# A change to a kernel

A Trainium2 kernel in raw Bass. Each change is traced through the code before it is run; then its result is given, and at the end why.

## The inputs

From the reference program:

~~~python
kernel_name = 'mk_cond_resid_d2_seqx_r8_08b205'
~~~

The reference program's inputs, by name, type and shape:

~~~text
x: float32 [128, 32, 256]
cond_2048: float32 [128, 256]
L0_cond_W_emb: float32 [256, 512]
L0_cond_b_emb: float32 [512]
L0_cond_g_norm: float32 [256]
L0_cond_W_qkv: float32 [256, 768]
L0_cond_g_q: float32 [16]
L0_cond_g_k: float32 [16]
L0_cond_W_out: float32 [256, 256]
L1_cond_W_ih: float32 [256, 768]
L1_cond_W_hh: float32 [256, 768]
L1_cond_b_ih: float32 [768]
L1_cond_b_hh: float32 [768]
~~~

## The kernel

This version passes the check below. Parts that the changes do not touch are left out, as marked.

~~~python
from contextlib import ExitStack
import concourse.bass as bass
from concourse import mybir
F32 = mybir.dt.float32
F32R = mybir.dt.float32r
ALU = mybir.AluOpType
ACT = mybir.ActivationFunctionType
AX_X = mybir.AxisListType.X
P = 128
B, T, D = 128, 32, 256
HEADS, DH = 16, 16
KC = D // P
GB = P // T
NG = B // GB
HC = HEADS // KC
PB = 32
NB = P // PB
KEY_STRIPS = ((0, 1), (1, 2), (3, 1))
BANK = 512
VW = DH + 1
# ... lines 21 to 23 left out
LAG_QK = 3
PE_X2T, PE_V, PE_S, PE_PV, PE_QKT, PE_OUT, PE_XT, PE_QK = 11, 4, 7, 8, 5, 10, 2, 3
ACT_LN, ACT_V, ACT_X2T, ACT_QKT, ACT_EXP, ACT_SQX, ACT_SQK, ACT_OT, ACT_XN, ACT_XHAT = 1, 4, 11, 5, 7, 0, 3, 9, 2, 1
DVE_QKN, DVE_SS, DVE_OT, DVE_MAX, DVE_RCP, DVE_XMOD, DVE_RES, DVE_O, DVE_PT = 4, 3, 8, 6, 7, 1, 9, 7, 6
POOL_XN, POOL_KEYS, POOL_OT, POOL_XLO, POOL_NEWTON = 3, 6, 10, 3, 1
SP_V, SP_KEYS = 5, 6
UNROLL = 4
FIRST_INPUTS = 13
FIRST_NORMED = 4
FIRST_PAIR = 2
FIRST_LOOPED = 12
# ... lines 35 to 37 left out
):
    ctx = ExitStack()
    with ctx:
        def sb(name, shape, dt=F32):
            return ctx.enter_context(nc.sbuf_tensor(name, shape, dt))
        def bank(name):
            return ctx.enter_context(nc.psum_tensor(name, [P, BANK], F32))
        def sem(name):
            return ctx.enter_context(nc.semaphore(name))
        ident = sb("ident", [P, P])
        stage_w = sb("stage_w", [P, KC, 3 * D])
        stage_wo = sb("stage_wo", [P, KC, D])
        w_emb_sb = sb("w_emb_sb", [P, KC, 2 * D])
        w_hh_sb = sb("w_hh_sb", [P, KC, 3 * D])
        wqkv_hi = sb("wqkv_hi", [P, KC, 3 * D], F32R)
        wqkv_lo = sb("wqkv_lo", [P, KC, 3 * D], F32R)
# ... lines 54 to 56 left out
        wih_hi = sb("wih_hi", [P, KC, 3 * D], F32R)
        wih_lo = sb("wih_lo", [P, KC, 3 * D], F32R)
        vec_rows = sb("vec_rows", [8, P])
        vec_cols = sb("vec_cols", [P, 8])
        bemb = vec_cols[:, 0:4]
# ... lines 62 to 68 left out
        mod_scale = sb("mod_scale", [P, KC, NG, GB])
        mod_shift = sb("mod_shift", [P, KC, NG, GB])
        condT = sb("condT", [P, KC, B])
        h = sb("h", [P, 4, D])
        hT_hi = sb("hT_hi", [P, KC, B], F32R)
        hT_lo = sb("hT_lo", [P, KC, B], F32R)
        x2_rows = w_emb_sb[:, :, :].rearrange("p c (s d) -> p (c s) d", s=2)
# ... lines 76 to 84 stand in the diff
        xn_hi = sb("xn_hi", [P, 2, D], F32R)
        xn_lo = sb("xn_lo", [P, 2, D], F32R)
        NS = 2 * HEADS + 1
        square_qk = sb("square_qk", [P, 2 * HEADS, DH + 1])
        ss = sb("ss", [P, 2, NS])
        threes = sb("threes", [P, NS])
# ... lines 91 to 95 left out
        norm_first = sb("norm_first", [P, 7, FIRST_NORMED])
        qkn = sb("qkn", [P, 2, 2 * D])
        qkT = sb("qkT", [P, 2, 2 * D])
        KD, KM = 2 * 2 * 2 * D, 2 * 2 * D
# ... lines 100 to 106 stand in the diff
        probsT = sb("probsT", [P, 2, HEADS, T])
        inv_sum = sb("inv_sum", [P, 2, HEADS])
# ... lines 109 to 127 left out
        p_s = ctx.enter_context(nc.psum_tensor("bank3", [P, 2 * BANK], F32))
        p_o = bank("bank5")
        p_qk2 = ctx.enter_context(nc.psum_tensor("bank6", [P, 2 * BANK], F32))
        p_qk = [p_qk2[:, BANK * i:BANK * i + BANK] for i in range(2)]
        p_xT, p_w = p_xTw[:, 0:D], p_xTw[:, D:2 * D]
        p_x2T, p_v = p_vx2[:, 0:D], p_vx2[:, D:2 * D]
        s_tiles = [p_s[:, BANK * i:BANK * i + D] for i in range(2)]
        s_heads = p_s[:, :].rearrange("p (i f) -> p i f", i=2)[:, :, 0:D].rearrange("p i (h k) -> p i h k", k=T)
# ... lines 136 to 138 left out
        emb_loaded = sem("emb_loaded")
        vec_loaded = sem("vec_loaded")
# ... lines 141 to 148 stand in the diff
        condT_ready = sem("condT_ready")
        emb_ps = sem("emb_ps")
        vec_ps = sem("vec_ps")
        vec_cols_ready = sem("vec_cols_ready")
        vec_ready = sem("vec_ready")
        scale_ready = sem("scale_ready")
        mod_ready = sem("mod_ready")
        k_diag_clear = sem("k_diag_clear")
# ... lines 157 to 163 stand in the diff
        wo_sum = sem("wo_sum")
        wo_hi_ready = sem("wo_hi_ready")
        wo_ready = sem("wo_ready")
        wih_hi_ready = sem("wih_hi_ready")
        wih_ready = sem("wih_ready")
        whh_hi_ready = sem("whh_hi_ready")
# ... lines 170 to 181 stand in the diff
        rs0_ready = sem("rs0_ready")
        newton_step = sem("newton_step")
        rs_ready = sem("rs_ready")
# ... lines 185 to 188 left out
        xn_hi_ready = sem("xn_hi_ready")
        xn_lo_ready = sem("xn_lo_ready")
        qk_ps = sem("qk_ps")
        v_ps = sem("v_ps")
# ... lines 193 to 199 stand in the diff
        k_diag_ready = [sem("k_diag_ready0"), sem("k_diag_ready1")]
        scores_clear = sem("scores_clear")
# ... lines 202 to 215 left out
        x2_ready = sem("x2_ready")
# ... lines 217 to 239 left out
        def group(base, u, lag, count=NG):
            g = base + (u - lag)
            if isinstance(g, int) and not 0 <= g < count:
                return None
            return g
        def later(g, n):
# ... lines 246 to 251 stand in the diff
            with eng.Fori(FIRST_LOOPED // UNROLL, NG // UNROLL) as q:
                for u in range(UNROLL):
                    body(q * UNROLL, u)
            for i in range(NG, last + 1):
                body(i - i % UNROLL, i % UNROLL)
        def turn_is(base, u, number):
            return isinstance(base, int) and base + u == number
# ... lines 259 to 265 left out
        rz_banks = [p.rearrange("p (c f) -> p c f", c=KC)[:, :, 0:2 * P] for p in (p_qk2[:, :], p_s[:, :])]
# ... lines 267 to 286 left out
        def _(sp):
# ... lines 288 to 300 left out
            load_x(FIRST_PAIR, 4, x_loaded[0])
            sp.wait_ge(qk_loaded[0], 16)
            sp.wait_ge(qk_loaded[1], 16)
            sp.dma_start(stage_w[:, :, 2 * D:3 * D], qkv_chunks[:, :, 2 * D:3 * D]).then_inc(wv_loaded, 16)
            load_x(4, 8, x_loaded[1])
            sp.dma_start(stage_wo[:, :, :], w_out.rearrange("(c p) n -> p c n", p=P)).then_inc(wo_loaded, 16)
            for i in range(2, FIRST_SPREAD):
# ... lines 308 to 318 stand in the diff
                sp.wait_ge(k_masked_ready, g + 1)
                for i, (first, count) in enumerate(KEY_STRIPS):
                    rows = slice(PB * first, PB * (first + count))
                    sp.dma_start(k_diag[rows, slot, i % 2, :, :, :].rearrange("p r j k -> p (r j k)"),
                                 k_masked[rows, slot, :, :].rearrange("p r f -> p (r f)"))\
                      .then_inc(k_diag_ready[slot], 16)
            def body(base, u):
                g = group(base, u, SP_KEYS)
                if g is not None:
# ... lines 328 to 334 stand in the diff
            for stored in x2_stored:
                sp.wait_ge(stored, 16 * (NG // 4))
            def load_rows(t, s):
                sp.dma_start(x2_rows[:, s, :], out[:, t, :]).then_inc(x2_loaded[s], 16)
            def store_rows(t, s):
                sp.wait_ge(y_ready, t + 1)
                sp.dma_start(out[:, t, :], x2_rows[:, s, :]).then_inc(out_done[s], 16)
            def rows(q, s):
# ... lines 343 to 361 left out
        def _(pool):
# ... lines 363 to 377 left out
            def shift(g, slot):
                pool.wait_ge(xmod_ready, g + 1)
                if isinstance(g, int) and g == 0:
                    pool.wait_ge(mod_ready, 1)
                if later(g, 2):
                    pool.wait_ge(xn_lo_ready, g - 1)
                pool.tensor_tensor(xn[:, slot, :].rearrange("p (c b t) -> p c b t", c=KC, b=GB),
# ... lines 385 to 390 stand in the diff
                    pool.wait_ge(w_ps, o - 1)
                pool.tensor_tensor(oT_lo[:, slot, :].rearrange("p (c b t) -> p b c t", c=KC, b=GB),
                                   oT[:, slot, :].rearrange("p (b c t) -> p b c t", c=KC, b=GB),
                                   oT_hi[:, slot, :].bitcast(F32).rearrange("p (c b t) -> p b c t", c=KC, b=GB),
                                   ALU.subtract).then_inc(oT_lo_ready, 1)
            def input_low_part(g, slot):
                pool.wait_ge(xn_hi_ready, g + 1)
                if later(g, 2):
                    pool.wait_ge(v_ps, g - 1)
                pool.tensor_tensor(xn_lo[:, slot, :], xn[:, slot, :], xn_hi[:, slot, :].bitcast(F32),
                                   ALU.subtract).then_inc(xn_lo_ready, 1)
            def newton(n, nslot):
                lo, hi = norm_columns(n)
# ... lines 404 to 414 stand in the diff
                if g is not None:
                    shift(g, (u - POOL_XN) % 2)
# ... lines 417 to 445 stand in the diff
                pool.tensor_tensor(wqkv_lo[:, k, cols], w_hh_sb[:, k, cols], wqkv_hi[:, k, cols].bitcast(F32),
                                   ALU.subtract).then_inc(whh_lo_ready, 1)
            pool.memset(threes[:, :], 3.0).then_inc(threes_ready, 1)
            pool.memset(square_qk[:, :, DH:DH + 1], 4.0 * RMS_EPS).then_inc(eps_ready, 1)
            pool.memset(v_rows[:, :, :, DH:VW], 1.0).then_inc(ones_ready, 1)
# ... lines 451 to 467 stand in the diff
                pool.tensor_copy(pair_hi[:, slot, :, :], x2T_pair(u)).then_inc(pair_hi_ready, 1)
            def low_pair(u, slot):
                pool.wait_ge(pair_hi_ready, u + 1)
                pool.sem_inc(pair_high_seen, 1)
                pool.tensor_tensor(pair_lo[:, slot, :, :], x2T_pair(u), pair_hi[:, slot, :, :].bitcast(F32),
                                   ALU.subtract).then_inc(pair_lo_ready, 1)
# ... lines 474 to 496 left out
        def _(act):
# ... lines 498 to 503 left out
            def first_squares(lo, hi):
                for n in range(lo, hi):
                    if n >= 1:
                        act.wait_ge(ssx_ready, n)
                    act.activation(square_x[:, :], x_in[:, n, :], ACT.Square, scale=SUM_SCALE_X,
                                   accum_out=norm_first[:, 0, n:n + 1]).then_inc(ssx_ready, 1)
            act.wait_ge(x_first_loaded, 16)
            act.wait_ge(eps_ready, 1)
            first_squares(0, FIRST_PAIR)
            act.wait_ge(ssx_ready, FIRST_PAIR)
            act.activation(norm_first[:, 2, 0:FIRST_PAIR], norm_first[:, 0, 0:FIRST_PAIR], ACT.Ln)\
               .then_inc(first_norm, 1)
# ... lines 516 to 530 stand in the diff
                act.wait_ge(ln_ready, LAG_QK)
                act.activation(norm_first[:, 3, second], norm_first[:, 2, second], ACT.Exp, scale=-0.5)\
                   .then_inc(rs0_ready, LAG_QK)
            def value_weights():
                act.wait_ge(wv_loaded, 16)
                act.copy(wqkv_hi[:, :, 2 * D:3 * D], stage_w[:, :, 2 * D:3 * D]).then_inc(wv_hi_ready, 1)
            def load_gate_weights(i):
                if i < KC:
# ... lines 539 to 562 stand in the diff
                act.wait_ge(ssqk_ready, n - LAG_QK + 1)
                if hi == NS:
# ... lines 565 to 567 left out
                act.activation(rs0[:, nslot, lo:hi], ln_ms[:, nslot, lo:hi], ACT.Exp,
                               scale=-0.5).then_inc(rs0_ready, 1)
            def values(v, slot):
# ... lines 571 to 578 stand in the diff
                act.copy(x2T[:, :].rearrange("p (c t g b) -> p c t g b", c=KC, t=T, b=GB)[:, :, :, d, :],
                         p_x2T.rearrange("p (c b t) -> p c t b", c=KC, b=GB)).then_inc(x2T_ready, 1)
            out_groups = out.rearrange("(g b) t d -> (b t) g d", b=GB)
            def store_results(o, slot):
                act.wait_ge(x2_ready, o + 1)
# ... lines 584 to 594 left out
            def input_squares(n, nslot):
                if isinstance(n, int):
                    if n % 4 == 0:
                        act.wait_ge(x_loaded[n // 4], 16)
                    if n == FIRST_LOOPED - 1:
# ... lines 600 to 606 stand in the diff
            def query_key_squares(g, slot):
                act.wait_ge(qk_ps, g + 1)
                if isinstance(g, int) and g == 0:
                    act.wait_ge(eps_ready, 2)
                act.activation(square_qk[:, :, 0:DH], p_qk[slot][:, :].rearrange("p (h d) -> p h d", d=DH), ACT.Square,
                               scale=SUM_SCALE_QK).then_inc(sq_ready, 1)
            def attention_high_part(g, slot):
# ... lines 614 to 616 left out
                act.copy(oT_hi[:, slot, :].rearrange("p (c b t) -> p b c t", c=KC, b=GB),
                         oT[:, slot, :].rearrange("p (b c t) -> p b c t", c=KC, b=GB)).then_inc(oT_hi_ready, 1)
            def input_high_part(m, slot):
                act.wait_ge(xn_ready, m + 1)
                if later(m, 2):
                    act.wait_ge(v_ps, m - 1)
                act.copy(xn_hi[:, slot, :], xn[:, slot, :]).then_inc(xn_hi_ready, 1)
            def scaled_input(n, slot):
# ... lines 625 to 632 stand in the diff
                act.activation(xhat[:, slot, :], x_in[:, n, 0:D], ACT.Copy,
                               scale=norm_first[:, 6, n:n + 1] if first else rs[:, slot, NS - 1:NS])\
                   .then_inc(xhat_ready, 1)
            def body(base, u):
                n = norm_item(base, u, ACT_LN)
                if n is not None:
# ... lines 639 to 652 stand in the diff
                g = group(base, u, ACT_EXP)
                if g is not None:
                    exponentials(g, (u - ACT_EXP) % 2)
                n = group(base, u, ACT_SQX)
                if n is not None and later(n, FIRST_NORMED):
# ... lines 658 to 662 left out
                if g is not None:
                    attention_high_part(g, (u - ACT_OT) % 2)
                m = group(base, u, ACT_XN)
                if m is not None:
                    input_high_part(m, (u - ACT_XN) % 2)
                n = group(base, u, ACT_XHAT)
# ... lines 669 to 689 stand in the diff
            pipeline(act, body, NG - 1 + ACT_X2T)
            act.wait_ge(x2T_ready, NG)
            def split_pair(u, slot):
                act.copy(pair_hi[:, slot, :, :], x2T_pair(u)).then_inc(pair_hi_ready, 1)
# ... lines 694 to 724 left out
        def _(dve):
# ... lines 726 to 733 left out
            first = [norm_first[:, i, 0:FIRST_PAIR] for i in range(7)]
# ... lines 735 to 742 left out
            def modulation():
                dve.wait_ge(vec_cols_ready, 1)
                dve.tensor_scalar(bemb1[:, :], bemb[:, 0:KC], 1.0, None, ALU.add).then_inc(vec_ready, 1)
                dve.wait_ge(emb_ps, 1)
                dve.wait_ge(vec_ready, 1)
                for c in range(KC):
                    last = dve.tensor_scalar(mod_scale[:, c, :, :].rearrange("p g b -> p (g b)"),
# ... lines 750 to 771 stand in the diff
                dve.tensor_tensor(wqkv_lo[:, :, 2 * D:3 * D], stage_w[:, :, 2 * D:3 * D],
                                  wqkv_hi[:, :, 2 * D:3 * D].bitcast(F32), ALU.subtract).then_inc(wv_ready, 1)
            def output_weights():
                dve.wait_ge(wo_loaded, 16)
                dve.wait_ge(ident_ready, 1)
                for c in range(KC):
                    last = dve.tensor_tensor(stage_wo[:, c, c * P:c * P + P], stage_wo[:, c, c * P:c * P + P],
# ... lines 779 to 781 left out
                dve.tensor_copy(wo_hi[:, :, :], stage_wo[:, :, :]).then_inc(wo_hi_ready, 1)
                dve.wait_ge(wo_hi_ready, 1)
                dve.tensor_tensor(wo_lo[:, :, :], stage_wo[:, :, :], wo_hi[:, :, :].bitcast(F32),
                                  ALU.subtract).then_inc(wo_ready, 1)
            def first_state():
                for c in range(KC):
# ... lines 788 to 799 stand in the diff
                                  p_qk[slot][:, :].rearrange("p (h d) -> p h d", d=DH),
                                  rs[:, nslot, 0:2 * HEADS].unsqueeze(2).broadcast_to([P, 2 * HEADS, DH]),
                                  ALU.mult).then_inc(qkn_ready, 1)
            def sums_of_squares(g, nslot):
                dve.wait_ge(sq_ready, g + 1)
                dve.tensor_reduce(ss[:, nslot, 0:2 * HEADS], square_qk[:, :, :],
# ... lines 806 to 854 left out
            def body(base, u):
# ... lines 856 to 872 left out
                if g is not None:
                    modulated(g, (u - DVE_XMOD) % 2)
# ... lines 875 to 885 stand in the diff
                g = group(base, u, DVE_PT)
                if g is not None:
                    probs_transposed(g, (u - DVE_PT) % 2)
# ... lines 889 to 896 stand in the diff
            pipeline(dve, body, NG - 1 + DVE_RES)
            dve.wait_ge(pair_hi_ready, 1)
            dve.tensor_tensor(pair_lo[:, 0, :, :], x2T_pair(0), pair_hi[:, 0, :, :].bitcast(F32),
                              ALU.subtract).then_inc(pair_lo_ready, 1)
            def step(base, s):
# ... lines 902 to 904 left out
                last = isinstance(t, int) and t == T - 1
                def cols(c):
# ... lines 907 to 954 left out
        def _(pe):
            def products(dst, hi, lo, whi, wlo, start=True):
                terms = [(a[c], w[c]) for c in range(KC) for a, w in ((hi, whi), (hi, wlo), (lo, whi))]
                for i, (a, w) in enumerate(terms):
                    last = pe.matmul(dst, a, w, start=start and i == 0, stop=i == len(terms) - 1,
                                     skip_group_check=True)
                return last
            def keep_busy(tile, count):
# ... lines 963 to 984 stand in the diff
            def gate_columns(weights, k, block):
                if block == "n":
                    return weights[:, k, 2 * D:3 * D]
                return weights[:, k, 0:2 * D].rearrange("p (g c a) -> p c g a", g=2, c=KC)[:, block]
            def add_product(dst, moved, weights, k, block):
                if block != "n":
                    dst = dst.rearrange("p (g a) -> p g a", g=2)
                return pe.matmul(dst, moved, gate_columns(weights, k, block), start=False, stop=True,
                                 skip_group_check=True)
# ... lines 994 to 1002 left out
            def input_term(e, pair_slot, block, k, term):
                part, weights = ((pair_hi, wih_hi), (pair_hi, wih_lo), (pair_lo, wih_hi))[term]
                return add_product(input_block(e, block), part[:, pair_slot, k, e * B:e * B + B], weights, k, block)
            def unread_products(tiles, count):
                for i in range(count):
                    dst = tiles[i % len(tiles)]
                    last = pe.matmul(dst, xn_hi[:, 1, 0:P], xn_lo[:, :, :].rearrange("p s f -> p (s f)")[:, 0:dst.shape[1]],
                                     start=True, stop=True)
                return last
            def clear_gates(e):
# ... lines 1013 to 1019 stand in the diff
                    for c in range(KC):
                        last = pe.matmul(p_qk[0][:, :], x_part[:, 0, c * P:c * P + P], w_part[:, c, 0:2 * D],
                                         start=i + c == 0, stop=i + c == len(terms), skip_group_check=True)
                last.then_inc(qk_ps, 1)
            def query_key_products(g, slot):
# ... lines 1025 to 1027 left out
                pe.wait_ge(xn_lo_ready, g + 1)
                if later(g, 2):
                    pe.wait_ge(qkn_ready, g - 1)
# ... lines 1031 to 1039 stand in the diff
                products(p_v, hi, lo, [wqkv_hi[:, c, 2 * D:3 * D] for c in range(KC)],
                         [wqkv_lo[:, c, 2 * D:3 * D] for c in range(KC)]).then_inc(v_ps, 1)
            def input_transposes(g, slot):
                pe.wait_ge(xhat_ready, g + 1)
                if later(g, 1):
                    pe.wait_ge(xmod_ready, g)
                for c in range(KC):
                    last = pe.transpose(p_xT[:, c * P:c * P + P], xhat[:, slot, c * P:c * P + P], ident[:, :])
                last.then_inc(xT_ps, 1)
            def result_transposes(d, slot):
# ... lines 1050 to 1053 left out
                for c in range(KC):
                    last = pe.transpose(p_x2T[:, c * P:c * P + P], x2[:, slot, c * P:c * P + P], ident[:, :])
                last.then_inc(x2T_ps, 1)
            def query_key_transposes(g, slot):
# ... lines 1058 to 1060 left out
                for m in range(2 * KC):
                    last = pe.transpose(p_qkT[:, m * P:m * P + P], qkn[:, slot, m * P:m * P + P], ident[:, :])
                last.then_inc(qkT_ps, 1)
            def scores(g, slot):
# ... lines 1065 to 1068 left out
                for c in range(KC):
                    for b in range(GB):
                        for i in range(2):
                            rows = slice(2 * PB * i, 2 * PB * i + 2 * PB)
                            last = pe.matmul(s_tiles[i][T * b:T * b + T, c * P:c * P + P]
                                             .rearrange("p (r n k) -> p n r k", r=2, k=T),
                                             qkT[rows, slot, c * P + T * b:c * P + T * b + T],
                                             k_diag[rows, slot, :, :, GB * c + b, :], start=True, stop=True)
# ... lines 1077 to 1083 stand in the diff
                    for j in range(4):
                        c, e = hq // 2, hq % 2
                        head = HC * c + 2 * j + e
                        column = HC * (j // 2) + NB * c + 2 * e + (0, 1, 1, 0)[j]
                        dst = p_o[32 * j:32 * j + 32, 0:GB * HEADS // 4 * VW]\
                            .rearrange("p (b n f) -> p b n f", b=GB, f=VW)[:, :, hq, :]
                        last = pe.matmul(dst, probsT[:, slot, column, :], v_diag[:, place, :, head, :],
# ... lines 1091 to 1103 left out
            def body(base, u):
# ... lines 1105 to 1127 left out
                if turn_is(base, u, PE_QK):
                    keep_busy(p_qk[1], 9)
# ... lines 1130 to 1132 left out
                if turn_is(base, u, NG - 1 + PE_QKT):
                    pe.wait_ge(qkn_ready, NG - 1)
# ... lines 1135 to 1168 stand in the diff
                        input_term(0, 0, block, k, term)
            pe.wait_ge(pair_lo_ready, 1)
            for block, done in zip(blocks, (rz_ps[0], n_ps, rz_ps[1])):
                for k in range(KC):
                    last = input_term(0, 0, block, k, 2)
                last.then_inc(done, 1)
            def step(base, s):
# ... lines 1176 to 1204 left out
                for k in range(KC):
                    state_high(e, 1, k)
                    last = state_low(e, 1, k)
# ... lines 1208 to 1223 left out
    for i, (shape, dtype) in enumerate(_OUTS):
# ... lines 1225 to 1229 left out
~~~

## The check

Each version is built for the chip and then run in the instruction-level simulator with its race detector on. The run must end, and the outputs must be finite and agree with the reference within bounds. A version can fail by a data race, a semaphore race, a deadlock, NaN or inf, wrong values, a read of memory that it has not written, or a refusal by the build. The simulator fills memory that was never written with NaN and refuses most reads of bytes that still belong to an earlier tile. The race detector takes semaphore waits and drains, with what follows from them, as order. Queue order serves between TensorE's matmuls and transposes, except in the row-tile case below; on another engine it does not order a compute instruction's write after an earlier compute instruction's read, whatever the distance. It also counts as data races, when nothing orders them, two engines on one PSUM bank and 32-partition quadrant, reads included; two matmuls from different row tiles of one tiling mode into one bank and quadrant; and two Pool instructions in which different Q7 cores both read or both write the same 16 partitions, the cores being counted from each operand's start partition. A wait on an engine's compute instruction covers its earlier compute instructions. Most reads of SBUF or PSUM bytes last written under another tensor's name are refused, padding included.

## Change 1, to the kernel above

~~~diff
--- before.py
+++ after.py
@@ -76,9 +76,10 @@
         cond_sb = h[:, 3, :]
         x_in = sb("x_in", [P, NG, D + 1])
         square_x = sb("square_x", [P, D + 1])
-        biases = x_in[:, 0:6, :].rearrange("p g d -> p (g d)")[:, 0:6 * D].rearrange("p (i f) -> p i f", i=2)
-        bias_n = biases[:, :, 2 * D:3 * D]
-        bias_rz = x_in[:, 6:8, :].rearrange("p g d -> p (g d)")[:, 0:2 * D].rearrange("p (c f) -> p c f", c=KC)
+        biases = sb("biases", [P, 2, 2 * D])
+        bias_n = biases[:, 1, :].rearrange("p (i f) -> p i f", i=2)
+        bias_sum = biases[:, 0, :].rearrange("p (g c a) -> p c g a", g=2, c=KC)
+        bias_other = stage_wo[:, :, :].rearrange("p c f -> p (c f)")
         xhat = sb("xhat", [P, 2, D])
         xmod = sb("xmod", [P, 2, D])
         xn = sb("xn", [P, 2, D])
@@ -100,7 +101,7 @@
         operands = sb("operands", [P, 14 * D])
         k_diag = operands[:, 0:KD].rearrange("p (s n r j k) -> p s n r j k", s=2, n=2, r=2, k=T)
         k_masked = operands[:, KD:KD + KM].rearrange("p (s r f) -> p s r f", s=2, r=2)
-        v_rows = sb("v_rows", [P, 2, HEADS, VW])
+        v_rows = sb("v_rows", [P, 4, HEADS, VW])
         v_diag = sb("v_diag", [P, 4, GB, HEADS, VW])
         row_max = sb("row_max", [P, 2, HEADS])
         logits = sb("logits", [P, 2, HEADS * T])
@@ -141,8 +142,8 @@
         qk_loaded = [sem(f"qk_loaded{c}") for c in range(KC)]
         wv_loaded = sem("wv_loaded")
         wo_loaded = sem("wo_loaded")
-        ih_loaded = sem("ih_loaded")
-        hh_loaded = sem("hh_loaded")
+        ih_loaded = [sem(f"ih_loaded{c}") for c in range(KC)]
+        hh_loaded = [sem(f"hh_loaded{c}") for c in range(KC)]
         ident_zero = sem("ident_zero")
         ident_ready = sem("ident_ready")
         condT_ps = sem("condT_ps")
@@ -157,7 +158,7 @@
         parity_step = sem("parity_step")
         ones_ready = sem("ones_ready")
         eps_ready = sem("eps_ready")
-        wqk_hi_ready = sem("wqk_hi_ready")
+        wqk_hi_ready = [sem(f"wqk_hi_ready{c}") for c in range(KC)]
         wqk_ready = sem("wqk_ready")
         wv_hi_ready = sem("wv_hi_ready")
         wv_ready = sem("wv_ready")
@@ -170,12 +171,13 @@
         whh_lo_ready = sem("whh_lo_ready")
         bias_ready = sem("bias_ready")
         gates_clear = [sem(f"gates_clear{e}") for e in range(2)]
-        bias_loaded = sem("bias_loaded")
+        bias_loaded = [(sem(f"bias_loaded{i}"), 16) for i in range(4)]
         rz_set = sem("rz_set")
         n_set = sem("n_set")
         threes_ready = sem("threes_ready")
         first_ss = sem("first_ss")
         first_norm = sem("first_norm")
+        second_norm = sem("second_norm")
         ssx_ready = sem("ssx_ready")
         ssqk_ready = sem("ssqk_ready")
         ln_ready = sem("ln_ready")
@@ -193,7 +195,7 @@
         sq_ready = sem("sq_ready")
         qkn_ready = sem("qkn_ready")
         v_ready = sem("v_ready")
-        v_diag_ready = [sem("v_diag_ready0"), sem("v_diag_ready1")]
+        v_diag_ready = [sem(f"v_diag_ready{i}") for i in range(4)]
         qkT_ps = sem("qkT_ps")
         qkT_ready = sem("qkT_ready")
         k_masked_ready = sem("k_masked_ready")
@@ -246,6 +248,8 @@
             return not isinstance(g, int) or g >= n
         def spread(g, slot, parts):
             return (g - slot) * (8 * parts) + 16 * parts
+        def spread_by_four(g, slot, parts):
+            return (g - slot) * (4 * parts) + 16 * parts
         def pipeline(eng, body, last):
             for i in range(FIRST_LOOPED):
                 body(i - i % UNROLL, i % UNROLL)
@@ -308,11 +312,11 @@
                 load_x(4 * i, 4 * i + 4, x_loaded[i])
             sp.wait_ge(k_diag_clear, 1)
             sp.wait_ge(ones_ready, 2)
-            def place_values(v, slot, place):
+            def place_values(v, slot):
                 sp.wait_ge(v_ready, v + 1)
                 for b in range(GB):
                     rows = slice(T * b, T * b + T)
-                    sp.dma_start(v_diag[rows, place, b, :, :].rearrange("p h f -> p (h f)"),
+                    sp.dma_start(v_diag[rows, slot, b, :, :].rearrange("p h f -> p (h f)"),
                                  v_rows[rows, slot, :, :].rearrange("p h f -> p (h f)"))\
                       .then_inc(v_diag_ready[slot], 16)
             def place_keys(g, slot):
@@ -328,7 +332,7 @@
                     place_keys(g, (u - SP_KEYS) % 2)
                 v = group(base, u, SP_V)
                 if v is not None:
-                    place_values(v, (u - SP_V) % 2, (u - SP_V) % 4)
+                    place_values(v, (u - SP_V) % 4)
                 if turn_is(base, u, SP_V):
                     load_x(4 * FIRST_SPREAD, NG, x_loaded[FIRST_SPREAD])
             pipeline(sp, body, NG - 1 + max(SP_V, SP_KEYS))
@@ -385,6 +389,15 @@
                                    xmod[:, slot, :].rearrange("p (c b t) -> p c b t", c=KC, b=GB),
                                    mod_shift[:, :, g, :].unsqueeze(3).broadcast_to([P, KC, GB, T]),
                                    ALU.add).then_inc(xn_ready, 1)
+            def summed_biases():
+                for done, count in bias_loaded:
+                    pool.wait_ge(done, count)
+                pool.tensor_tensor(biases[:, 0, :], biases[:, 0, :], bias_other, ALU.add).then_inc(bias_ready, 1)
+            def gate_weights(c, half):
+                cols = slice(half * 3 * P, half * 3 * P + 3 * P)
+                pool.wait_ge(wih_hi_ready, c + 1)
+                pool.tensor_tensor(wih_lo[:, c, cols], stage_w[:, c, cols], wih_hi[:, c, cols].bitcast(F32),
+                                   ALU.subtract).then_inc(wih_ready, 1)
             def attention_low_part(o, slot):
                 pool.wait_ge(oT_hi_ready, o + 1)
                 if later(o, 2):
@@ -404,11 +417,11 @@
                 y0, a, b = rs0[:, nslot, lo:hi], newton_a[:, nslot, lo:hi], newton_b[:, nslot, lo:hi]
                 pool.wait_ge(rs0_ready, n + 1)
                 pool.tensor_tensor(a, y0, y0, ALU.mult).then_inc(newton_step, 1)
-                pool.wait_ge(newton_step, 3 * n + 1)
+                pool.wait_ge(newton_step, (n - LAG_QK) * 3 + 1)
                 pool.tensor_tensor(b, a, ss[:, nslot, lo:hi], ALU.mult).then_inc(newton_step, 1)
-                pool.wait_ge(newton_step, 3 * n + 2)
+                pool.wait_ge(newton_step, (n - LAG_QK) * 3 + 2)
                 pool.tensor_tensor(a, threes[:, lo:hi], b, ALU.subtract).then_inc(newton_step, 1)
-                pool.wait_ge(newton_step, 3 * n + 3)
+                pool.wait_ge(newton_step, (n - LAG_QK) * 3 + 3)
                 pool.tensor_tensor(rs[:, nslot, lo:hi], a, y0, ALU.mult).then_inc(rs_ready, 1)
             def body(base, u):
                 g = group(base, u, POOL_XN)
@@ -417,29 +430,22 @@
                 k = group(base, u, POOL_KEYS)
                 if k is not None:
                     mask_keys(k, (u - POOL_KEYS) % 2)
+                for i in range(2 * KC):
+                    if turn_is(base, u, NG + i):
+                        gate_weights(i // 2, i % 2)
+                    if turn_is(base, u, NG + PE_QKT + (0, 0, 1, 2)[i]):
+                        state_weights(i // 2, i % 2)
+                if turn_is(base, u, FIRST_LOOPED - 1):
+                    summed_biases()
                 o = group(base, u, POOL_OT)
                 if o is not None:
                     attention_low_part(o, (u - POOL_OT) % 2)
                 g = group(base, u, POOL_XLO)
                 if g is not None:
                     input_low_part(g, (u - POOL_XLO) % 2)
-                if turn_is(base, u, POOL_XLO):
-                    second_norms()
                 n = norm_item(base, u, POOL_NEWTON)
                 if n is not None:
                     newton(n, (u - POOL_NEWTON) % 2)
-                for i in range(2 * KC):
-                    if turn_is(base, u, NG + POOL_XLO + 3 + i):
-                        state_weights(i // 2, i % 2)
-                if turn_is(base, u, NG + POOL_XLO):
-                    summed_biases()
-            def summed_biases():
-                pool.wait_ge(bias_loaded, 32)
-                for c in range(KC):
-                    last = pool.tensor_tensor(bias_rz[:, c, :].rearrange("p (g a) -> p g a", g=2),
-                                              *(biases[:, i, 0:2 * D].rearrange("p (g c a) -> p c g a", g=2, c=KC)[:, c]
-                                                for i in range(2)), ALU.add)
-                last.then_inc(bias_ready, 1)
             def state_weights(k, half):
                 cols = slice(half * 3 * P, half * 3 * P + 3 * P)
                 pool.wait_ge(whh_hi_ready, k + 1)
@@ -451,17 +457,12 @@
             pool.memset(v_diag[:, :, :, :, :], 0.0).then_inc(ones_ready, 1)
             pool.wait_ge(threes_ready, 1)
             pool.wait_ge(ones_ready, 2)
-            def second_norms():
-                second = [norm_first[:, i, FIRST_PAIR:FIRST_NORMED] for i in range(7)]
-                pool.wait_ge(rs0_ready, LAG_QK)
-                pool.tensor_tensor(second[4], second[3], second[3], ALU.mult).then_inc(newton_step, LAG_QK)
-                pool.wait_ge(newton_step, LAG_QK)
-                pool.tensor_tensor(second[5], second[4], second[0], ALU.mult).then_inc(newton_step, LAG_QK)
-                pool.wait_ge(newton_step, 2 * LAG_QK)
-                pool.tensor_tensor(second[4], threes[:, 0:FIRST_PAIR], second[5], ALU.subtract)\
-                    .then_inc(newton_step, LAG_QK)
-                pool.wait_ge(newton_step, 3 * LAG_QK)
-                pool.tensor_tensor(second[6], second[4], second[3], ALU.mult).then_inc(rs_ready, LAG_QK)
+            pool.wait_ge(qk_loaded[1], 16)
+            pool.tensor_copy(wqkv_hi[:, 1, 0:2 * D], stage_w[:, 1, 0:2 * D]).then_inc(wqk_hi_ready[1], 1)
+            pool.wait_ge(wqk_hi_ready[1], 1)
+            pool.wait_ge(first_norm, 6)
+            pool.tensor_tensor(wqkv_lo[:, 1, 0:2 * D], stage_w[:, 1, 0:2 * D], wqkv_hi[:, 1, 0:2 * D].bitcast(F32),
+                               ALU.subtract).then_inc(wqk_ready, 1)
             pipeline(pool, body, NG - 1 + POOL_OT)
             pool.wait_ge(x2T_ready, NG)
             def high_pair(u, slot):
@@ -516,15 +517,22 @@
             act.wait_ge(first_norm, 1)
             act.activation(norm_first[:, 3, 0:FIRST_PAIR], norm_first[:, 2, 0:FIRST_PAIR], ACT.Exp, scale=-0.5)\
                .then_inc(first_norm, 1)
+            act.wait_ge(qk_loaded[0], 16)
+            act.copy(wqkv_hi[:, 0, 0:2 * D], stage_w[:, 0, 0:2 * D]).then_inc(wqk_hi_ready[0], 1)
             act.wait_ge(vec_ps, 1)
             act.copy(vec_cols[:, :], p_o[:, 0:8]).then_inc(vec_cols_ready, 1)
-            def projection_weights(c):
-                act.wait_ge(qk_loaded[c], 16)
-                act.copy(wqkv_hi[:, c, 0:2 * D], stage_w[:, c, 0:2 * D]).then_inc(wqk_hi_ready, 1)
-            projection_weights(0)
-            def second_norms():
+            def shifts():
+                act.wait_ge(vec_cols_ready, 1)
+                act.wait_ge(emb_ps, 2)
+                for c in range(KC):
+                    last = act.activation(mod_shift[:, c, :, :].rearrange("p g b -> p (g b)"),
+                                          p_s[:, BANK + c * B:BANK + c * B + B], ACT.Identity,
+                                          bias=bemb[:, KC + c:KC + c + 1])
+                last.then_inc(mod_ready, 1)
+            def second_squares():
                 act.wait_ge(x_loaded[0], 16)
                 first_squares(FIRST_PAIR, FIRST_NORMED)
+            def second_norms():
                 second = slice(FIRST_PAIR, FIRST_NORMED)
                 act.wait_ge(ssx_ready, FIRST_NORMED)
                 act.activation(norm_first[:, 2, second], norm_first[:, 0, second], ACT.Ln).then_inc(ln_ready, LAG_QK)
@@ -539,24 +547,27 @@
                     act.wait_ge(wqk_ready, KC)
                     act.wait_ge(wv_ready, 1)
                 source, staged, loaded = ((w_ih, stage_w, ih_loaded), (w_hh, w_hh_sb, hh_loaded))[i // KC]
-                act.dma_start(staged[:, i % KC, :], source[(i % KC) * P:(i % KC) * P + P, :]).then_inc(loaded, 16)
-            def gate_weights():
-                act.wait_ge(ih_loaded, 16 * KC)
-                act.copy(wih_hi[:, :, :], stage_w[:, :, :]).then_inc(wih_hi_ready, 1)
+                act.dma_start(staged[:, i % KC, :], source[(i % KC) * P:(i % KC) * P + P, :]).then_inc(loaded[i % KC], 16)
+            def gate_weights(c):
+                act.wait_ge(ih_loaded[c], 16)
+                act.copy(wih_hi[:, c, :], stage_w[:, c, :]).then_inc(wih_hi_ready, 1)
             def state_weights(k):
-                act.wait_ge(hh_loaded, 16 * KC)
+                act.wait_ge(hh_loaded[k], 16)
                 act.wait_ge(qk_ps, NG)
                 act.wait_ge(v_ps, NG)
                 act.copy(wqkv_hi[:, k, :], w_hh_sb[:, k, :]).then_inc(whh_hi_ready, 1)
-            def load_biases():
-                act.wait_ge(x2_ready, 8)
-                for i, vector in enumerate((b_hh, b_ih)):
-                    act.dma_start(biases[:, i, :], vector.unsqueeze(0).broadcast_to([P, 3 * D])).then_inc(bias_loaded, 16)
+            def load_bias(i):
+                if i == 0:
+                    act.wait_ge(wo_ready, 1)
+                vector, cols, space = ((b_ih, slice(0, 2 * D), bias_other), (b_hh, slice(0, 2 * D), biases[:, 0, :]),
+                                       (b_hh, slice(2 * D, 3 * D), bias_n[:, 0, :]),
+                                       (b_ih, slice(2 * D, 3 * D), bias_n[:, 1, :]))[i]
+                act.dma_start(space, vector[cols].unsqueeze(0).broadcast_to(list(space.shape)))                   .then_inc(bias_loaded[i][0], 16)
             def first_state():
                 for c in range(KC):
                     act.copy(hT_hi[:, c, :], condT[:, c, :]).then_inc(hi_ready[c], 1)
             def set_gates(e):
-                act.copy(rz_banks[e], bias_rz[:, :, :]).then_inc(rz_set, 1)
+                act.copy(rz_banks[e].rearrange("p c (g a) -> p c g a", g=2), bias_sum).then_inc(rz_set, 1)
                 act.copy(n_banks[e].rearrange("p (i f) -> p i f", i=2), bias_n).then_inc(n_set, 1)
             def roots(n, nslot):
                 lo, hi = norm_columns(n)
@@ -571,8 +582,6 @@
                 act.wait_ge(v_ps, v + 1)
                 if later(v, 4):
                     act.wait_ge(o_ps, v - 3)
-                if later(v, 2):
-                    act.wait_ge(v_diag_ready[slot], spread(v - 2, slot, GB))
                 act.copy(v_rows[:, slot, :, 0:DH], p_v.rearrange("p (h d) -> p h d", h=HEADS)).then_inc(v_ready, 1)
             def result(d):
                 act.wait_ge(x2T_ps, d + 1)
@@ -600,7 +609,8 @@
                         for loaded in x_loaded[FIRST_LOOPED // 4:]:
                             act.wait_ge(loaded, 16)
                 act.wait_ge(ssx_ready, n)
-                act.wait_ge(rs_ready, n - 1)
+                if later(n, LAG_QK + 2):
+                    act.wait_ge(rs_ready, n - LAG_QK - 1)
                 act.sem_inc(square_x_free, 1)
                 act.activation(square_x[:, :], x_in[:, n, :], ACT.Square, scale=SUM_SCALE_X,
                                accum_out=ss[:, nslot, NS - 1:NS]).then_inc(ssx_ready, 1)
@@ -625,8 +635,10 @@
                 first = isinstance(n, int) and n < FIRST_NORMED
                 if first and n < FIRST_PAIR:
                     act.wait_ge(first_norm, 6)
+                elif first:
+                    act.wait_ge(second_norm, 4)
                 else:
-                    act.wait_ge(rs_ready, LAG_QK if first else n + 1)
+                    act.wait_ge(rs_ready, n - LAG_QK + 1)
                 if later(n, 2):
                     act.wait_ge(xT_ps, n - 1)
                 act.sem_inc(xhat_free, 1)
@@ -639,14 +651,15 @@
                     roots(n, (u - ACT_LN) % 2)
                 v = group(base, u, ACT_V)
                 if v is not None:
-                    values(v, (u - ACT_V) % 2)
+                    values(v, (u - ACT_V) % 4)
                 d = group(base, u, ACT_X2T)
                 if d is not None:
                     result(d)
                     if (u - ACT_X2T) % 2 == 1:
                         store_results(d, (u - ACT_X2T) % 4)
-                if turn_is(base, u, NG + ACT_QKT):
-                    gate_weights()
+                for c in range(KC):
+                    if turn_is(base, u, FIRST_LOOPED - KC + c):
+                        gate_weights(c)
                 g = group(base, u, ACT_QKT)
                 if g is not None:
                     queries_keys(g, (u - ACT_QKT) % 2)
@@ -669,21 +682,24 @@
                 if n is not None and not turn_is(base, u, ACT_XHAT + 1):
                     scaled_input(n, (u - ACT_XHAT) % 2)
                 if turn_is(base, u, ACT_XHAT):
+                    shifts()
                     scaled_input(1, 1)
-                    projection_weights(1)
-                    second_norms()
+                    second_squares()
                 for i in range(2 * KC):
                     if turn_is(base, u, FIRST_LOOPED - 2 * KC + i):
                         load_gate_weights(i)
                 if turn_is(base, u, ACT_XN):
+                    second_norms()
                     value_weights()
-                if turn_is(base, u, NG):
-                    load_biases()
+                for i in range(4):
+                    if turn_is(base, u, FIRST_LOOPED - 4 + i):
+                        load_bias(i)
                 for k in range(KC):
                     if turn_is(base, u, NG + ACT_V + k):
                         state_weights(k)
-                if turn_is(base, u, NG - 2 + ACT_OT):
+                if turn_is(base, u, FIRST_LOOPED - 2):
                     first_state()
+                if turn_is(base, u, NG - 3 + ACT_OT):
                     act.wait_ge(bias_ready, 1)
                     act.wait_ge(gates_clear[0], 1)
                     set_gates(0)
@@ -750,22 +766,27 @@
                                              p_s[:, c * B:c * B + B], bemb1[:, c:c + 1], gnorm[:, c:c + 1],
                                              ALU.add, ALU.mult)
                 last.then_inc(scale_ready, 1)
-            def shifts_and_gains():
-                for c in range(KC):
-                    last = dve.tensor_scalar(mod_shift[:, c, :, :].rearrange("p g b -> p (g b)"),
-                                             p_s[:, (KC + c) * B:(KC + c) * B + B], bemb[:, KC + c:KC + c + 1], None,
-                                             ALU.add)
-                last.then_inc(mod_ready, 1)
-                for c in range(KC):
-                    projection_weights(c)
+            def weights_and_gains():
+                projection_weights()
                 dve.scalar_tensor_tensor(out=gqk[:, :], in0=gq_col, scalar=DH ** -0.5, in1=gk_col,
                                          op0=ALU.mult, op1=ALU.mult).then_inc(vec_ready, 1)
                 dve.wait_ge(parity_step, 2)
                 dve.wait_ge(vec_ready, 2)
                 dve.tensor_scalar(gqk_parity[:, :], parity[:, :], gqk[:, 0:1], None, ALU.mult).then_inc(vec_ready, 1)
-            def projection_weights(c):
-                dve.wait_ge(wqk_hi_ready, c + 1)
-                dve.tensor_tensor(wqkv_lo[:, c, 0:2 * D], stage_w[:, c, 0:2 * D], wqkv_hi[:, c, 0:2 * D].bitcast(F32),
+            def second_norms():
+                second = [norm_first[:, i, FIRST_PAIR:FIRST_NORMED] for i in range(7)]
+                dve.wait_ge(rs0_ready, LAG_QK)
+                dve.tensor_tensor(second[4], second[3], second[3], ALU.mult).then_inc(second_norm, 1)
+                dve.wait_ge(second_norm, 1)
+                dve.tensor_tensor(second[5], second[4], second[0], ALU.mult).then_inc(second_norm, 1)
+                dve.wait_ge(second_norm, 2)
+                dve.tensor_tensor(second[4], threes[:, 0:FIRST_PAIR], second[5], ALU.subtract)\
+                   .then_inc(second_norm, 1)
+                dve.wait_ge(second_norm, 3)
+                dve.tensor_tensor(second[6], second[4], second[3], ALU.mult).then_inc(second_norm, 1)
+            def projection_weights():
+                dve.wait_ge(wqk_hi_ready[0], 1)
+                dve.tensor_tensor(wqkv_lo[:, 0, 0:2 * D], stage_w[:, 0, 0:2 * D], wqkv_hi[:, 0, 0:2 * D].bitcast(F32),
                                   ALU.subtract).then_inc(wqk_ready, 1)
             def value_weights():
                 dve.wait_ge(wv_hi_ready, 1)
@@ -788,12 +809,8 @@
                     dve.wait_ge(hi_ready[c], 1)
                     dve.tensor_tensor(hT_lo[:, c, :], condT[:, c, :], hT_hi[:, c, :].bitcast(F32),
                                       ALU.subtract).then_inc(lo_ready[c], 1)
-            def gate_weights(c):
-                dve.wait_ge(wih_hi_ready, 1)
-                dve.tensor_tensor(wih_lo[:, c, :], stage_w[:, c, :], wih_hi[:, c, :].bitcast(F32),
-                                  ALU.subtract).then_inc(wih_ready, 1)
             def normalized(g, slot, nslot):
-                dve.wait_ge(rs_ready, g + LAG_QK + 1)
+                dve.wait_ge(rs_ready, g + 1)
                 if later(g, 2):
                     dve.wait_ge(qkT_ps, g - 1)
                 dve.tensor_tensor(qkn[:, slot, :].rearrange("p (h d) -> p h d", d=DH),
@@ -875,11 +892,8 @@
                 o = group(base, u, DVE_RES)
                 if o is not None:
                     residual(o, (u - DVE_RES) % 4)
-                if turn_is(base, u, NG - 2 + DVE_RES):
+                if turn_is(base, u, FIRST_LOOPED - 1):
                     first_state()
-                    gate_weights(0)
-                if turn_is(base, u, NG - 1 + DVE_RES):
-                    gate_weights(1)
                 o = group(base, u, DVE_O)
                 if o is not None:
                     attention_output(o, (u - DVE_O) % 2)
@@ -889,8 +903,9 @@
                 if turn_is(base, u, 0):
                     modulation()
                 if turn_is(base, u, DVE_XMOD):
-                    shifts_and_gains()
+                    weights_and_gains()
                 if turn_is(base, u, DVE_XMOD + 1):
+                    second_norms()
                     value_weights()
                 if turn_is(base, u, 5):
                     output_weights()
@@ -963,22 +978,24 @@
                 for _ in range(count):
                     pe.transpose(tile[:, 0:P], ident[:, :], ident[:, :])
             pe.wait_ge(ident_ready, 1)
-            keep_busy(p_qk[1], 11)
+            keep_busy(p_qk[1], 14)
             pe.wait_ge(cond_loaded, 16)
             for c in range(KC):
                 last = pe.transpose(p_w[:, c * B:c * B + B], cond_sb[:, c * P:c * P + P], ident[:, :])
             last.then_inc(condT_ps, 1)
-            keep_busy(p_qk[1], 3)
+            keep_busy(p_qk[1], 5)
             pe.wait_ge(condT_ready, 1)
             pe.wait_ge(emb_loaded, 16)
-            for m in range(2 * KC):
-                for c in range(KC):
-                    last = pe.matmul(p_s[:, m * B:m * B + B], w_emb_sb[:, c, m * P:m * P + P], condT[:, c, :],
-                                     start=c == 0, stop=c == KC - 1)
-            last.then_inc(emb_ps, 1)
+            for part in range(2):
+                for m in range(KC):
+                    for c in range(KC):
+                        last = pe.matmul(p_s[:, part * BANK + m * B:part * BANK + m * B + B],
+                                         w_emb_sb[:, c, (part * KC + m) * P:(part * KC + m) * P + P], condT[:, c, :],
+                                         start=c == 0, stop=c == KC - 1)
+                last.then_inc(emb_ps, 1)
             pe.wait_ge(vec_loaded, 16 * 4)
             pe.transpose(p_o[:, 0:8], vec_rows[:, :], ident[0:8, 0:8]).then_inc(vec_ps, 1)
-            keep_busy(p_qk[1], 8)
+            keep_busy(p_qk[1], 12)
             def projection_input(slot):
                 return ([xn_hi[:, slot, c * P:c * P + P] for c in range(KC)],
                         [xn_lo[:, slot, c * P:c * P + P] for c in range(KC)])
@@ -1013,7 +1030,8 @@
                 return unread_products([rz_banks[e][:, 0, :], rz_banks[e][:, 1, :], n_banks[e][:, :]], 3)
             def first_query_key_products():
                 terms = [(xn_hi, wqkv_hi), (xn_hi, wqkv_lo), (xn_lo, wqkv_hi)]
-                ready = [((xn_hi_ready, 1), (wqk_hi_ready, KC)), ((wqk_ready, KC),), ((xn_lo_ready, 1),)]
+                ready = [((xn_hi_ready, 1), (wqk_hi_ready[0], 1), (wqk_hi_ready[1], 1)), ((wqk_ready, KC),),
+                         ((xn_lo_ready, 1),)]
                 for i, (x_part, w_part) in enumerate(terms):
                     for signal, count in ready[i]:
                         pe.wait_ge(signal, count)
@@ -1031,9 +1049,20 @@
                 hi, lo = projection_input(slot)
                 products(p_qk[slot][:, :], hi, lo, [wqkv_hi[:, c, 0:2 * D] for c in range(KC)],
                          [wqkv_lo[:, c, 0:2 * D] for c in range(KC)]).then_inc(qk_ps, 1)
+            def first_value_projection():
+                pe.wait_ge(wv_hi_ready, 1)
+                terms = [(xn_hi, wqkv_hi), (xn_lo, wqkv_hi), (xn_hi, wqkv_lo)]
+                for i, (x_part, w_part) in enumerate(terms):
+                    if i == 2:
+                        pe.wait_ge(wv_ready, 1)
+                    for c in range(KC):
+                        last = pe.matmul(p_v, x_part[:, 0, c * P:c * P + P], w_part[:, c, 2 * D:3 * D],
+                                         start=i + c == 0, stop=i + c == len(terms), skip_group_check=True)
+                last.then_inc(v_ps, 1)
             def value_projection(g, slot):
                 if isinstance(g, int) and g == 0:
-                    pe.wait_ge(wv_ready, 1)
+                    first_value_projection()
+                    return
                 if later(g, 1):
                     pe.wait_ge(v_ready, g)
                 hi, lo = projection_input(slot)
@@ -1077,7 +1106,7 @@
                 last.then_inc(s_ps, 1)
             def attention_products(g, slot, place):
                 pe.wait_ge(probsT_ready, g + 1)
-                pe.wait_ge(v_diag_ready[slot], spread(g, slot, GB))
+                pe.wait_ge(v_diag_ready[place], spread_by_four(g, place, GB))
                 if later(g, 1):
                     pe.wait_ge(o_ready, g)
                 for hq in range(HEADS // 4):
@@ -1135,34 +1164,33 @@
                     unread_products([rz_banks[0][:, 0, :]], 6)
                 if turn_is(base, u, NG + PE_QKT):
                     pe.wait_ge(qkn_ready, NG)
-                    unread_products([rz_banks[0][:, 0, :], rz_banks[0][:, 1, :]], 6)
-                if turn_is(base, u, NG + 1 + PE_QKT):
                     pe.wait_ge(qkT_ready, NG)
                     unread_products([rz_banks[0][:, 0, :], rz_banks[0][:, 1, :]], 3)
                     clear_gates(0).then_inc(gates_clear[0], 1)
-                if turn_is(base, u, NG + 3 + PE_QKT):
+                if turn_is(base, u, NG + 2 + PE_QKT):
                     pe.wait_ge(rz_set, 1)
                     pe.wait_ge(n_set, 1)
                     for k in range(KC):
                         pe.wait_ge(lo_ready[k], 1)
                         for block in blocks:
                             state_low(0, block, k)
+                if turn_is(base, u, NG + 3 + PE_QKT):
+                    state_high_terms(wqkv_hi)
                 if turn_is(base, u, NG + 4 + PE_QKT):
-                    state_high_terms(wqkv_hi)
+                    pe.wait_ge(whh_lo_ready, 4)
+                    state_high_terms(wqkv_lo)
             blocks = (0, "n", 1)
             def state_high_terms(weights):
                 for k in range(KC):
                     for block in blocks:
                         add_product(state_block(0, block), hT_hi[:, k, :], weights, k, block)
             pipeline(pe, body, NG - 1 + PE_X2T)
-            pe.wait_ge(whh_lo_ready, 4)
-            state_high_terms(wqkv_lo)
             pe.wait_ge(logits_ready, NG)
             pe.wait_ge(o_ready, NG)
-            unread_products([rz_banks[1][:, 0, :], rz_banks[1][:, 1, :]], 5)
+            unread_products([rz_banks[1][:, 0, :], rz_banks[1][:, 1, :]], 9)
             clear_gates(1).then_inc(gates_clear[1], 1)
             pe.wait_ge(pair_hi_ready, 1)
-            pe.wait_ge(wih_ready, KC)
+            pe.wait_ge(wih_ready, 2 * KC)
             for block in blocks:
                 for k in range(KC):
                     for term in range(2):
~~~

### Trace

1. The hunks, in order.
- Views: `biases` becomes its own tensor [P,2,2D]; `bias_other` views `stage_wo`; `bias_sum` and `bias_n` view `biases`.
- `v_rows` grows from 2 to 4 slots.
- Semaphores: `ih_loaded`, `hh_loaded`, `wqk_hi_ready` become per chunk; `bias_loaded` becomes four pairs; `second_norm` is new; `v_diag_ready` has four.
- `spread_by_four` is added; SP places values by `(u - SP_V) % 4`.
- Pool: new `summed_biases` at turn `FIRST_LOOPED - 1`, new `gate_weights`, moved `state_weights`, newton counts less 3n, second norms removed, chunk 1 of the query-key weight split added.
- ACT: `shifts` (p_s second bank), split second squares/norms, per-chunk gate weights, `load_bias(i)` at turns 8 to 11, earlier `first_state`, changed `rs_ready` counts.
- DVE: `second_norms`, one projection chunk, no gate weights, earlier `first_state`.
- PE: embedding products in two banks, first value projection, v_diag waits, later gate terms.

2. Values. Does the removed `act.wait_ge(v_diag_ready[slot], ...)` leave `v_rows` overwritten while a DMA reads it? For v = 4, slot 0: ACT waits `o_ps` >= 1. PE's `attention_products(0)` waited `v_diag_ready[0]` >= spread_by_four(0,0,4) = 64, all four DMAs of group 0. For g = 4 the value is 4·16 + 64 = 128; for g = 31, place 3, it is 28·16 + 64 = 512, eight trips of 64. The DMA reads precede the reuse, and the next increments on a place come after `o_ps`. The memset of `v_rows[:, :, :, DH:VW]` covers all four slots. Closed.

3. Norm counts. `rs_ready` no longer gets 3 from Pool's second norms. For the first item, n = 3, `newton_step` waits are 1, 2, 3 and `rs_ready` becomes 1; `normalized(0)` waits 1. `scaled_input(4)` waits 4 - 3 + 1 = 2, which newton(4) supplies. `rs0_ready` still gets 3 from ACT, so newton(3) waits 4 after one `roots`. `norm_item` is left out, but the offsets agree with these. `second_norm` is counted 1 to 4 by DVE alone, each step waiting for the last. Closed.

4. Embedding. `emb_ps` is 1 after the first bank of `p_s` and 2 after the second. DVE's `modulation` reads columns 0 to 255 after 1; PE meanwhile writes columns 512 upward, in another bank. ACT `shifts` reads the second bank after 2. The Trainium skill's PSUM page counts collisions by bank and quadrant, so the two do not meet. `mod_ready` is waited for by Pool's `shift(0)`. Closed.

5. Query-key weights. Pool writes `wqkv_hi[:, 1, ...]` after `qk_loaded[1]`, waits on its own semaphore, then subtracts. ACT and DVE do chunk 0. `wqk_ready` reaches 2 from two engines, and the waits ask for KC = 2, the total. Pool's wait for `first_norm` 6 rests on the first norms, part of which is left out; the printed part of ACT does not wait on Pool's chunk there. Closed as far as printed.

6. Bias buffers. `load_bias(0)` writes `stage_wo` after `wo_ready` 1, which DVE raises after its last read of `stage_wo`. The shapes are [P,512] for items 0 and 1 and [P,256] for 2 and 3. Each DMA has its own semaphore. Growth of `biases` and `v_rows` is 4096 + 2176 bytes; the full total cannot be formed from the printed lines.

7. When does Pool reach `summed_biases`, and is ACT then able to issue all four loads? Pool runs `if turn_is(base, u, FIRST_LOOPED - 1): summed_biases()`, turn 11 (base 8, u 3), and waits `for done, count in bias_loaded: pool.wait_ge(done, count)`. ACT issues with `if turn_is(base, u, FIRST_LOOPED - 4 + i): load_bias(i)`: items 0, 1, 2, 3 at ACT turns 8, 9, 10, 11. So Pool turn 11 needs the end of ACT turn 11.

8. What does ACT need to get to that line of turn 11? Earlier in the same body stands `m = group(base, u, ACT_XN)` with ACT_XN = 2, so m = 9, and `input_high_part` begins `act.wait_ge(xn_ready, m + 1)`, that is 10. `xn_ready` is raised by 1 in Pool's `shift`. Pool calls `shift` for `group(base, u, POOL_XN)` with POOL_XN = 3: at Pool turn 11 this is g = 8, which makes `xn_ready` 9. `shift(9)` is in Pool turn 12, after `summed_biases`.

9. Is the skew read correctly? At the start, ACT turn 2 runs `input_high_part(0)`, needing `xn_ready` 1, given by Pool turn 3; in that same Pool turn `input_low_part(0)` waits `xn_hi_ready` 1 from ACT turn 2. The engines' turns are thus offset by one on purpose: Pool turn t + 1 goes with ACT turn t. ACT turn 10 needs `xn_ready` 9, satisfied by Pool turn 11's `shift(8)` which stands ahead of the bias wait, so items 0 to 2 are issued. Item 3 is not: ACT is held at `xn_ready` >= 10.

10. Can another path break it? `bias_loaded[3]` is incremented only by `load_bias(3)`. That DMA sits on ACT's own instruction stream behind the blocked wait, and a sequencer's later instructions do not pass its wait. An additional increment of `xn_ready` in an omitted line would let ACT read `xn` before it was written, so none can be supposed. Pool waits for ACT's DMA; ACT waits for Pool's `shift(9)`. The cycle is closed whatever the timing.

11. Remaining places. ACT's `gate_weights(c)` at turns 10 and 11 waits for chunks issued at turns 8 and 9; these need `wqk_ready` 2 and `wv_ready` 1, raised by early turns. DVE's `first_state` at turn 11 waits for `hi_ready`, raised by ACT at turn 10, and DVE holds no `xn_ready` increment. Pool's `gate_weights` at turns 32 to 35 and the PE changes at the tail are never reached.

12. Forecast. No earlier race was found in the printed lines: the `v_rows` reuse closes through `o_ps`, and the PSUM banks are apart. The certain fault is the wait cycle at Pool turn 11 and ACT turn 11, on every schedule, so the run should stop there with no engine able to advance.

Verdict before the run: it deadlocks (chance of passing: 4 in 100).

### Result

The version deadlocked.

~~~text
DeadlockException: Deadlock detected!
simulate(): machine quiescent with 8 timeline(s) still parked — deadlock:
  Core 0: PE waits for PL, PL waits for ACT, ACT waits for PE.
  The program has branches, so an instruction said to be still to come may never run.
  Core 0: PE is stuck at I-3142 (EventSemaphore, just before kernel.py:974): oT_lo_ready (Sem198) is 1 and must be >= 2. PL I-481 (TensorTensor, kernel.py:405) would add 1, but comes 1 instruction after I-479, where PL is stuck; 14 more instructions would add to it.
  Core 0: PL is stuck at I-479 (TensorTensor, kernel.py:395): bias_loaded3 (Sem152) is 0 and must be >= 16. ACT I-1231 (DMACopy, kernel.py:565) would add 16, but comes 8 instructions after I-1219, where ACT is stuck.
  Core 0: ACT is stuck at I-1219 (Activation, kernel.py:621): qk_ps (Sem171) is 8 and must be >= 9. PE I-3160 (Matmult, kernel.py:974) would add 1, but comes 16 instructions after I-3142, where PE is stuck; 7 more instructions would add to it.
  Core 0: DVE is stuck at I-1990 (EventSemaphore, just before kernel.py:856): xT_ps (Sem166) is 9 and must be >= 10. PE I-3152 (Matmult, kernel.py:1076) would add 1, but comes 9 instructions after I-3142, where PE is stuck; 6 more instructions would add to it.
  Core 0: SP is stuck at I-142 (DMACopy, kernel.py:326): k_masked_ready (Sem182) is 6 and must be >= 7. PL I-525 (TensorTensor, kernel.py:378) would add 1, but comes 16 instructions after I-479, where PL is stuck; 9 more instructions would add to it.
~~~

## Trying a fix

Steps 7 to 10 found the fault: PL holds at `bias_loaded3` 0 of 16, ACT before `load_bias(3)`. ACT stops earlier than forecast, at `qk_ps` 8 of 9, since PE lacks `oT_lo_ready` 2. All loads must precede ACT turn 11; moving them keeps the early sum.

~~~diff
--- before.py
+++ after.py
@@ -693,5 +693,5 @@
                     value_weights()
                 for i in range(4):
-                    if turn_is(base, u, FIRST_LOOPED - 4 + i):
+                    if turn_is(base, u, FIRST_LOOPED - 5 + i):
                         load_bias(i)
                 for k in range(KC):
~~~

The loads now leave at ACT turns 7 to 10. The failed run completed ACT turn 10 with Pool held at this sum, so item 3 is issued and Pool goes on. The new `wo_ready` wait at ACT turn 7 rests on DVE turn 5, which needs no later ACT turn. No buffer or count changes. The main risk is a fault in the loop or tail that the deadlock hid. Chance of passing: 83 in 100.

The patched version passed the check.

The run confirms that issuing the fourth load a turn earlier removes the cycle (simulator only; not run on a chip). The patch cures the fault; it gives up one turn of delay before each load. "All loads must precede ACT turn 11" is too strong: only the fourth was late, and it could also stand in turn 11 ahead of ACT's `qk_ps` wait, or the Pool sum could come later. The `wo_ready` wait is moved, not "new", and the claim about DVE turn 5 rests partly on left-out lines. No other printed place shows the slip.

## Why change 1 failed

Each engine runs its instructions in order and stops at a wait. Before the change `load_biases` came at ACT turn 32 and Pool summed at turn 35, so the loads were issued well ahead of the wait. A chip's sequencers should halt on the same unmet semaphores, so this is harm, not only an objection of the checker (inferred; not run on a chip).

The trace in hindsight. Step 7 decided it, and holds. Some details are false. Step 1 says "newton counts less 3n", but the three waits fall by `3 * LAG_QK`, which is 9, as step 3 uses them; and its "later gate terms" on PE are issued earlier than before, `state_low` at `NG + 2 + PE_QKT` instead of `NG + 3 + PE_QKT`. Neither bears on the deadlock. Step 9, "ACT is held at `xn_ready` >= 10", and step 10, "ACT waits for Pool's `shift(9)`": ACT is held earlier in turn 11, and the cycle runs through PE. The `xn_ready` wait of step 8 is recounted correctly and would have closed a second cycle behind it. The call of `query_key_squares` is in left-out lines, but PE_QK, POOL_OT and PE_OUT were printed. Steps 3 and 5 rest partly on left-out lines; the pass of the patched version settles them for the simulator.

To carry over. When a wait for another engine's work is moved into an early pipeline turn, find the turn and place that issue the last counted increment, then check that nothing the issuing engine waits for up to there, directly or through a third engine, needs work that the waiting engine does only after the moved wait.
